# A change to a kernel

A Trainium2 kernel in raw Bass. Each change is traced through the code before it is run; then its result is given, and at the end why.

## The inputs

From the reference program:

~~~python
kernel_name = 'mk_decoder_preln_d1_seqx_r4_5d173c'
~~~

The reference program's inputs, by name, type and shape:

~~~text
x: float32 [8, 512, 256]
ctx_1024: float32 [8, 64, 256]
L0_attn_Wqa: float32 [256, 64]
L0_attn_Wqb: float32 [64, 256]
L0_attn_Wkva: float32 [256, 32]
L0_attn_Wkvb: float32 [32, 128]
L0_attn_Wout: float32 [256, 256]
L0_attn_bout: float32 [256]
L0_xattn_wq: float32 [256, 1024]
L0_xattn_wk: float32 [256, 1024]
L0_xattn_wv: float32 [256, 1024]
L0_xattn_wo: float32 [1024, 256]
L0_xattn_bo: float32 [256]
L0_xattn_w1: float32 [256, 1024]
L0_xattn_b1: float32 [1024]
L0_xattn_w2: float32 [1024, 256]
L0_xattn_b2: float32 [256]
L0_xattn_ln1_g: float32 [256]
L0_xattn_ln1_b: float32 [256]
L0_xattn_ln2_g: float32 [256]
L0_xattn_ln2_b: float32 [256]
L0_ffn_W1: float32 [1024, 256]
L0_ffn_b1: float32 [1024]
L0_ffn_W2: float32 [256, 1024]
L0_ffn_b2: float32 [256]
~~~

## The kernel

This version passes the check below. Parts that the changes do not touch are left out, as marked.

~~~python
from collections import namedtuple
from contextlib import ExitStack
import numpy as np
import concourse.bass as bass
from concourse import mybir
F32 = mybir.dt.float32
F32R = mybir.dt.float32r
BF16 = mybir.dt.bfloat16
ALU = mybir.AluOpType
ACT = mybir.ActivationFunctionType
AX_X = mybir.AxisListType.X
P = 128
B = 8
S = 512
TT = S // P
E = 256
C = E // P
H = 16
KVH = 4
G = H // KVH
D = E // H
# ... lines 22 to 24 left out
XH = 16
XD = 64
XI = XH * XD
XT = XI // P
# ... lines 29 to 34 left out
PAIRS = [(0, 0), (0, 1), (0, 2), (1, 0), (1, 1), (2, 0)]
PARTS = 3
SROWS = len(PAIRS) * D
MROWS = 3
SPLIT = 512
# ... lines 40 to 53 left out
    sums = np.zeros((XT, P, 32), np.float32)
# ... lines 55 to 65 left out
def project_programs(nc, sems, a, scr):
    with ExitStack() as ctx:
        def sb(name, shape, dt):
            return ctx.enter_context(nc.sbuf_tensor("p1_" + name, shape, dt))
# ... lines 70 to 76 stand in the diff
        NOUT = 3 * 16
        KW = KVH * D
        ident = sb("ident", [P, P], F32)
# ... lines 80 to 88 left out
        eps = sb("eps", [P, TT], F32)
        minus_half = sb("minus_half", [P, TT], F32)
        x = sb("x", [P, 2, TT, E], F32)
        stats = sb("stats", [P, 2, TT, 6], F32)
        mv = sb("mv", [P, 2, TT, 2], F32)
        var = sb("var", [P, 2, TT], F32)
        rstd = sb("rstd", [P, 2, TT], F32)
# ... lines 96 to 112 left out
        zeroed = sem("zeroed")
# ... lines 114 to 118 left out
        pool_step = sem("pool_step")
# ... lines 120 to 140 left out
        released = sem("released")
# ... lines 142 to 291 left out
        def gpsimd(pool, behind):
            def rsqrt(k):
                pool.wait_ge(stats_ready, 1)
                pool.sem_inc(stats_ready, -1)
                nc.gpsimd.tensor_tensor(var[:, k], mv[:, k, :, 1], eps[:, :], ALU.add).then_inc(pool_step, 1)
                pool.wait_ge(pool_step, 1)
                pool.sem_inc(pool_step, -1)
                nc.gpsimd.tensor_tensor(rstd[:, k], var[:, k], minus_half[:, :], ALU.pow).then_inc(rstd_ready, 1)
            def pair(ahead):
                for step in range(RING):
                    rows = P if step % UNITS < 2 else KW
                    pool.wait_ge(turned, 1)
                    pool.sem_inc(turned, -1)
                    nc.gpsimd.tensor_tensor(rot[0:rows, step], xc[0:rows, step], xs[0:rows, step], ALU.add).then_inc(rot_ready, 1)
                    if ahead and step < 2:
                        rsqrt(step)
            for k in range(2):
                rsqrt(k)
            with pool.Fori(0, B // 2 - 1):
                pair(True)
            pair(False)
# ... lines 313 to 439 left out
            pe.sem_inc(XR_free, -2)
# ... lines 441 to 471 stand in the diff
        loaded = sem("loaded")
        minus_set = sem("minus_set")
        consts_pe = sem("consts_pe")
        q_in = [[sem(f"q_in{k}_{g}") for g in range(KVH)] for k in range(2)]
        kv_in = [[sem(f"kv_in{k}_{z}") for z in range(2)] for k in range(2)]
        A_ready = sem("A_ready")
        A_free = sem("A_free")
        dve_step = sem("dve_step")
        maxima_done = sem("maxima_done")
        pool_step = sem("pool_step")
# ... lines 482 to 497 left out
        AUNITS = [(3, 0, 1), (2, 0, 1), (3, 1, 1), (2, 1, 1), (1, 0, 2), (3, 2, 1), (2, 2, 1), (3, 3, 1), (2, 3, 1),
                  (1, 2, 2), (0, 0, 4)]
        AB = 4
# ... lines 501 to 503 left out
        def place(s, turn=True):
            return s + 1 if turn and s >= TURN else s
# ... lines 506 to 530 stand in the diff
                sp.sem_inc(o_ready, -1)
                sp.dma_start(scr["o"][b, g], o[:, g % 2, :]).then_inc(o_out[g % 2], 16)
            def turn_over(done, o_group, fresh):
# ... lines 534 to 537 left out
                        load_keys(sp, b, k, g // 2)
# ... lines 539 to 545 stand in the diff
                    elif has_next:
                        maxima(1 - k, 0)
                    if g >= 1:
                        turn_over(b, g - 1, (b + 2, k, g - 1) if more else None)
                    elif not first:
# ... lines 551 to 556 stand in the diff
                else:
# ... lines 558 to 563 left out
            batch(1, 1, False, True, True)
            with sp.Fori(1, B // 2 - 1) as it:
# ... lines 566 to 580 stand in the diff
                nc.vector.tensor_copy(ident_b[:, :], ident[:, :])
                nc.vector.tensor_copy(mask_b[:, :], mask[:, S - P:S]).then_inc(consts_pe, 1)
            def maxima(g):
                for u, (i, r0, n) in enumerate(AUNITS):
                    bank, w, h = psA[(len(AUNITS) * g + u) % AB], P * (i + 1), g * G + r0
                    dve.wait_ge(A_ready, 1)
                    dve.sem_inc(A_ready, -1)
                    if n == 1:
                        nc.vector.tensor_tensor_reduce(out=bank[:, 0:w], in0=bank[:, 0:w], in1=mask[:, S - w:S], scale=1.0,
                                                       scalar=MASKED, op0=ALU.add, op1=ALU.max,
                                                       accum_out=mx[:, h, i:i + 1]).then_inc(A_free, 1)
                    else:
                        nc.vector.tensor_reduce(mx[:, h:h + n, i], bank[:, 0:n * w].rearrange("p (r k) -> p r k", r=n), AX_X,
                                                ALU.max).then_inc(A_free, 1)
            front({"constants": constants, "masks": masks})
            with dve.Fori(0, B):
# ... lines 597 to 605 stand in the diff
                                        ).then_inc(masked, 1)
            def split(g):
# ... lines 608 to 611 left out
                nc.gpsimd.tensor_copy(hi, rows).then_inc(pool_step, 1)
                pool.wait_ge(pool_step, 1)
                pool.sem_inc(pool_step, -1)
# ... lines 615 to 617 left out
                nc.gpsimd.tensor_copy(mid, mrem[:, :]).then_inc(pool_step, 1)
                pool.wait_ge(pool_step, 1)
                pool.sem_inc(pool_step, -1)
                nc.gpsimd.tensor_tensor(low, mrem[:, :], mid, ALU.subtract).then_inc(split_ready, 1)
            front({})
            weight, pieces = weight_splitter(nc, pool, stage, *split_sems, splits)
            done = [0]
            def weights(n):
                for _i in range(n):
# ... lines 627 to 633 stand in the diff
                        if j == TT - 1 and (g + AHEAD < KVH or has_next):
# ... lines 635 to 640 stand in the diff
            weights(EARLY)
            split(1)
            weights(EARLY)
            for b in range(SPLIT_BATCHES):
# ... lines 645 to 652 stand in the diff
                load_values(act, 1, 1, z)
            for i in range(2):
                act.sem_inc(o_out[i], 16)
            def out(g):
                act.wait_ge(O_ready, 1)
                act.sem_inc(O_ready, -1)
                act.wait_ge(o_out[g % 2], 16)
                act.sem_inc(o_out[g % 2], -16)
                nc.scalar.activation(o[:, g % 2, :], psO[:, :], ACT.Copy).then_inc(o_ready, 1)
            def maxima(bank, g):
                act.wait_ge(S_ready, 1)
                act.sem_inc(S_ready, -1)
                nc.scalar.activation(mrows[:, g, :], bank[0:MROWS * NG, 0:P], ACT.Copy).then_inc(exp_done, 1)
                act.drain().then_inc(m_ready, 1)
            def batch(first, has_next):
                for g in range(KVH):
                    turn = g + 1 < KVH or has_next
                    for s, (j, r0, n) in enumerate(SUNITS):
                        if turn and s == TURN:
                            maxima(psS[TURN % SB], (g + 1) % KVH)
                        w = widths[j]
# ... lines 674 to 680 stand in the diff
                        if s == OUT_AT and (g >= 1 or not first):
                            out((g - 1) % KVH)
            maxima(psS[0], 0)
            act.wait_ge(released, 1)
            act.sem_inc(released, -1)
            batch(True, True)
# ... lines 687 to 694 stand in the diff
                    pe.wait_ge(kv_in[k][g // 2], 16 * (len(PAIRS) + 1))
# ... lines 696 to 700 left out
                bank = psA[(len(AUNITS) * g + unit) % AB]
# ... lines 702 to 709 stand in the diff
            def maxima(bank, g):
                pe.wait_ge(split_ready, 1)
                pe.sem_inc(split_ready, -1)
                nc.tensor.matmul(bank[0:MROWS * NG, 0:P], msplit[:, g].rearrange("p i x -> p (i x)"), ident_b[:, :],
                                 start=True, stop=True).then_inc(S_ready, 1)
# ... lines 715 to 724 stand in the diff
                pe.wait_ge(masked, 1)
                pe.sem_inc(masked, -1)
# ... lines 727 to 734 stand in the diff
            def batch(k, first, has_next):
                used = [0 if first else WAITED - KVH * RING]
# ... lines 737 to 776 left out
            pe.wait_ge(minus_set, 1)
            pe.sem_inc(minus_set, -1)
            batch(0, True, True)
            batch(1, False, True)
            with pe.Fori(1, B // 2 - 1):
                batch(0, False, True)
# ... lines 783 to 811 stand in the diff
            units += [(S_, 1)] if t == 0 else []
            units += [(K_, t + 1, 0)] if follows else []
# ... lines 814 to 818 left out
            units += [(V_, t + 1, 0)] if follows else []
# ... lines 820 to 852 stand in the diff
        psKV = [ps(f"psKV{i}", [P, S]) for i in range(KV_BANKS)]
        psMN = [ps(f"psMN{i}", [P, S]) for i in range(MN_BANKS)]
        pools = {}
        bank = {}
# ... lines 857 to 861 left out
        const_in = sem("const_in")
        small_in = sem("small_in")
        cols_ready = sem("cols_ready")
        cols_done = sem("cols_done")
        cx_in = sem("cx_in")
        stage_in = [sem(f"stage_in{i}") for i in range(2)]
        stage_free = [sem(f"stage_free{i}") for i in range(2)]
        wo_in = sem("wo_in")
# ... lines 870 to 872 left out
        zeroed = sem("zeroed")
        pool_step = sem("pool_step")
        var_ready = sem("var_ready")
        rs_ready = sem("rs_ready")
        cn_ready = sem("cn_ready")
# ... lines 878 to 885 left out
        KV_free = sem("KV_free")
        MN_free = sem("MN_free")
# ... lines 888 to 901 left out
        n_out = [sem(f"n_out{z}") for z in range(BT)]
        rden_ready = sem("rden_ready")
        rden_out = sem("rden_out")
# ... lines 905 to 916 stand in the diff
                    if (t, z) == (NTILE - 3, BT - 1):
# ... lines 918 to 931 left out
                if t == 0:
                    sp.wait_ge(rden_ready, 1)
                    sp.sem_inc(rden_ready, -1)
                    sp.dma_start(scr["rden"].rearrange("b h t -> (b h) t"), sums[:, :]).then_inc(rden_out, 16)
                    behind["sums"]()
# ... lines 937 to 978 stand in the diff
# ... lines 979 to 983 left out
                    nc.scalar.activation(k2[:, cols], tile[:, :], ACT.Square).then_inc(KV_free, 1)
                    if i == 1:
                        act.drain().then_inc(k_ready, 1)
                elif u[0] == V_:
                    _, t, i = u
# ... lines 989 to 1011 left out
                elif u[0] == N_:
                    _, t, z, i = u
# ... lines 1014 to 1021 left out
                    nc.scalar.activation(nh[:, z, 2 * i:2 * i + 2, :].rearrange("p t n -> p (t n)"), tile[:, :],
# ... lines 1023 to 1029 stand in the diff
                dve.sem_inc(step, -1)
            def heads(x):
# ... lines 1032 to 1044 left out
            def ternary(tile, i, cc, nn):
# ... lines 1046 to 1048 left out
                nc.vector.engine_nop().then_inc(MN_free, 1)
                nc.vector.tensor_scalar(nthr[:, :], thr[:, :], -0.5, None, ALU.mult)
                stepped(nc.vector.tensor_scalar(half[:, :], thr[:, :], 0.5, None, ALU.mult))
                stepped(nc.vector.tensor_scalar(tern, stage[i], nthr[:, 0:1], None, ALU.is_lt))
# ... lines 1053 to 1071 stand in the diff
                last = nc.vector.tensor_scalar(cx[:, t, :], cx[:, t, :], mv[:, t, 0:1], rstd[:, t:t + 1], ALU.subtract, ALU.mult)
            last.then_inc(cn_ready, 1)
            for u in units:
# ... lines 1075 to 1080 left out
                                            ).then_inc(cn_parts, 1)
# ... lines 1082 to 1087 stand in the diff
                    if i == 0 and q == 0:
# ... lines 1089 to 1091 left out
                        nc.vector.tensor_tensor(wol[:, :, :], wo[:, :, :], woh[:, :, :].bitcast(F32), ALU.subtract).then_inc(wo_parts, 1)
                    dve.wait_ge(ternT_ready, 1)
                    dve.sem_inc(ternT_ready, -1)
                    if i == 0:
                        dst, src = w["t1"][:, :, 2 * q * P:(2 * q + 2) * P], tile[:, :].rearrange("p (c n) -> p c n", c=C)
                    else:
                        dst, src = w["t2"][:, 2 * q:2 * q + 2, :], tile[:, :].rearrange("p (t n) -> p t n", t=2)
# ... lines 1099 to 1110 left out
                elif u[0] == N_:
# ... lines 1112 to 1124 left out
                    if t == 0 and (z, i) == (1, 3):
                        dve.wait_ge(sums_in, 16)
                        dve.sem_inc(sums_in, -16)
# ... lines 1128 to 1155 stand in the diff
                        pe.sem_inc(cn_parts, -C)
# ... lines 1157 to 1213 left out
                if u in behind:
                    if u == (M_, NTILE - 1, 0, 1):
                        pe.wait_ge(KV_free, KV_BANKS)
                        pe.sem_inc(KV_free, -KV_BANKS)
                    behind[u]()
            pe.wait_ge(MN_free, MN_BANKS)
            pe.sem_inc(MN_free, -MN_BANKS)
# ... lines 1221 to 1232 stand in the diff
        Stage = namedtuple("Stage", "name kind first pair")
# ... lines 1234 to 1240 left out
        S_PAIR, A_PAIR = 0, 1
# ... lines 1242 to 1280 stand in the diff
        sums = psY[2 * S_PAIR]
        const_in = sem("const_in")
# ... lines 1283 to 1295 left out
        pool_step = sem("pool_step")
# ... lines 1297 to 1968 left out
                def close():
                    stage, m = held.pop(0)
                    finish(stage, m)
                    if stage is MLP and m == 0:
                        attention_rows()
                    transposes(finished, (stage.name, m))
# ... lines 1975 to 2005 left out
def decoder_block(nc, a, out):
    def dram(name, shape, dt=F32):
        return nc.dram_tensor(name, shape, dt).ap()
    scr = {"q": dram("q_parts", [3, D, B, H, S], BF16), "k": dram("k_parts", [3, B, D, KVH, S], BF16),
# ... lines 2010 to 2058 stand in the diff
    w = {name: (sb(name + "_hi", [P, k, n], F32R), sb(name + "_lo", [P, k, n], F32R))
# ... lines 2060 to 2063 left out
    vectors = (("bout", "L0_attn_bout", C), ("ln1_g", "L0_xattn_ln1_g", C), ("ln1_b", "L0_xattn_ln1_b", C),
# ... lines 2065 to 2067 left out
    w["all_columns"] = sb("columns", [P, w["ncols"]], F32)
    w["vectors"] = []
    at = 0
# ... lines 2071 to 2078 left out
def split_list(a, w, cw):
    some = SPLIT // P
    selectors = [(a["selectors"][t:t + some].rearrange("t p m -> p t m"), w["spread_sel"][:, t:t + some, :], None)
                 for t in range(0, XT, some)]
    def piece(at, n):
        return slice(at, min(at + SPLIT, n))
    return selectors + [(a[source][c * P:(c + 1) * P, piece(at, hi.shape[2])], hi[:, c, piece(at, hi.shape[2])], lo[:, c, piece(at, hi.shape[2])])
            for source, (hi, lo) in (("L0_xattn_wk", cw["wk"]), ("L0_xattn_wv", cw["wv"]),
                                     ("L0_attn_Wout", w["wout"]), ("L0_xattn_w1", w["w1"]), ("L0_xattn_w2", w["w2"]),
                                     ("L0_xattn_wq", w["wq"]))
            for c in range(hi.shape[1]) for at in range(0, hi.shape[2], SPLIT)]
def weight_splitter(nc, pool, stage, stage_in, hi_done, lo_done, splits):
    def staged(i):
        shape = splits[i][0].shape
# ... lines 2093 to 2098 left out
        _, hi, lo = splits[i]
# ... lines 2100 to 2137 left out
~~~

## The check

Each version is built for the chip and then run in the instruction-level simulator with its race detector on. The run must end, and the outputs must be finite and agree with the reference within bounds. A version can fail by a data race, a semaphore race, a deadlock, NaN or inf, wrong values, a read of memory that it has not written, or a refusal by the build. The simulator fills memory that was never written with NaN and refuses most reads of bytes that still belong to an earlier tile.

## Change 1, to the kernel above

~~~diff
--- before.py
+++ after.py
@@ -70,7 +70,7 @@
         def ps(name, shape):
             return ctx.enter_context(nc.psum_tensor("p1_" + name, shape, F32))
         def sem(name):
-            return sems.enter_context(nc.semaphore("p1_" + name))
+            return sems.new("p1_" + name)
         UNITS = 3
         RING = 2 * UNITS
         T0_AT = 3
@@ -441,31 +441,35 @@
         return Programs(sync, gpsimd, scalar, vector, tensor), released
 def attend_programs(nc, sems, a, scr, splits, split_sems, released):
     with ExitStack() as ctx:
-        def sb(name, shape, dt):
-            return ctx.enter_context(nc.sbuf_tensor("p2_" + name, shape, dt))
+        def sb(name, shape, dt, side="left"):
+            return ctx.enter_context(nc.sbuf_tensor("p2_" + name, shape, dt, side=side))
         def ps(name, shape):
             return ctx.enter_context(nc.psum_tensor("p2_" + name, shape, F32))
         def sem(name):
-            return sems.enter_context(nc.semaphore("p2_" + name))
+            return sems.new("p2_" + name)
         AHEAD = 2
         NG = G * TT
         widths = [S - P * j for j in range(TT)]
         starts = [G * sum(widths[:j]) for j in range(TT)]
-        probs = sb("probs", [P, 2, G * sum(widths)], F32)
-        o = sb("o", [P, 2, S], F32)
+        stage = [sb(f"stage{i}", [P, SPLIT], F32, "right") for i in range(2)]
+        qs_0 = sb("qs0", [P, H, S], BF16, "right")
+        ks_0 = sb("ks0", [P, KVH, S], BF16, "right")
+        v_0 = sb("v0", [P, KVH, TT, 2 * D], F32, "right")
+        probs_0 = sb("probs0", [P, G * sum(widths)], F32)
+        qs = [qs_0, sb("qs1", [P, H, S], BF16)]
+        ks = [ks_0, sb("ks1", [P, KVH, S], BF16)]
+        v = [v_0, sb("v1", [P, KVH, TT, 2 * D], F32)]
         ident = sb("ident", [P, P], F32)
         ident_b = sb("ident_b", [P, P], BF16)
         SB = 3
         mask = sb("mask", [P, S], F32)
         mask_b = sb("mask_b", [P, P], BF16)
-        qs = sb("qs", [P, 2, H, S], BF16)
-        ks = sb("ks", [P, 2, KVH, S], BF16)
-        v = sb("v", [P, 2, KVH, TT, 2 * D], F32)
         mx = sb("mx", [P, H, TT], F32)
         mrem = sb("mrem", [P, NG], F32)
         msplit = sb("msplit", [P, KVH, MROWS, NG], BF16)
         mrows = sb("mrows", [MROWS * NG, KVH, P], BF16)
-        stage = [sb(f"stage{i}", [P, SPLIT], F32) for i in range(2)]
+        probs = [probs_0, sb("probs1", [P, G * sum(widths)], F32)]
+        o = sb("o", [P, 2, S], F32)
         psA = [ps(f"psA{i}", [P, S]) for i in range(4)]
         psS = [ps(f"psS{i}", [P, S]) for i in range(SB)]
         psO = ps("psO", [P, S])
@@ -506,25 +510,25 @@
         def load_keys(queue, b, k, z):
             two = slice(z * KVH // 2, (z + 1) * KVH // 2)
             for row, (_, pk) in enumerate(PAIRS):
-                queue.dma_start(ks[row * D:(row + 1) * D, k, two].rearrange("p g t -> p (g t)"),
+                queue.dma_start(ks[k][row * D:(row + 1) * D, two].rearrange("p g t -> p (g t)"),
                                 scr["k"][pk, b, :, two].rearrange("d g t -> d (g t)")).then_inc(kv_in[k][z], 16)
         def load_values(queue, b, k, z):
             two = slice(z * KVH // 2, (z + 1) * KVH // 2)
-            queue.dma_start(v[:, k, two].rearrange("p g t n -> p (g t n)"),
+            queue.dma_start(v[k][:, two].rearrange("p g t n -> p (g t n)"),
                             scr["v"][b].rearrange("p (z n) -> p z n", z=2)[:, z]).then_inc(kv_in[k][z], 16)
-        def sync(sp, front):
+        def sync(sp, behind, front):
             def constants():
                 for dst, src in ((ident[:, :], a["ident"]), (mask[:, S - P:S], a["mask"])):
                     sp.dma_start(dst, src).then_inc(loaded, 16)
             def load_queries(b, k, g):
                 heads = slice(g * G, (g + 1) * G)
                 for row, (pq, _) in enumerate(PAIRS):
-                    sp.dma_start(qs[row * D:(row + 1) * D, k, heads, :].rearrange("p h t -> p (h t)"),
+                    sp.dma_start(qs[k][row * D:(row + 1) * D, heads, :].rearrange("p h t -> p (h t)"),
                                  scr["q"][pq, :, b, heads, :].rearrange("d h t -> d (h t)")).then_inc(q_in[k][g], 16)
             def maxima(k, g):
                 sp.wait_ge(m_ready, 1)
                 sp.sem_inc(m_ready, -1)
-                sp.dma_start(qs[SROWS:SROWS + MROWS, k, g * G:(g + 1) * G, :].rearrange("i h t -> i (h t)"), mrows[:, g, :]
+                sp.dma_start(qs[k][SROWS:SROWS + MROWS, g * G:(g + 1) * G, :].rearrange("i h t -> i (h t)"), mrows[:, g, :]
                              ).then_inc(m_in[g], 16)
             def store(b, g):
                 sp.wait_ge(o_ready, 1)
@@ -539,7 +543,7 @@
                 store(done, o_group)
                 if fresh is not None and g % 2 == 1:
                     load_values(sp, b, k, g // 2)
-            def batch(b, k, first, more, has_next):
+            def batch(b, k, first, more, has_next, behind={}):
                 for g in range(KVH):
                     if g + 1 < KVH:
                         maxima(k, g + 1)
@@ -551,6 +555,8 @@
                         turn_over(b - 1, KVH - 1, (b + 1, 1 - k, KVH - 1) if has_next else None)
                     if first and g + 1 < KVH:
                         load_queries(1, 1, g + 1)
+                    if g in behind:
+                        behind[g]()
             def first_batch(n):
                 if n < KVH:
                     load_queries(0, 0, n)
@@ -566,15 +572,17 @@
                 for k in range(2):
                     batch(2 * it + k, k, False, True, True)
             batch(B - 2, 0, False, False, True)
-            batch(B - 1, 1, False, False, False)
+            batch(B - 1, 1, False, False, False, behind)
             store(B - 1, KVH - 1)
             for i in range(2):
                 sp.wait_ge(o_out[i], 16)
                 sp.sem_inc(o_out[i], -16)
-        def vector(dve, front):
+        def vector(dve, behind, front):
             def constants():
                 nc.vector.memset(mask[:, 0:S - P], 0.0)
-                nc.vector.memset(ks[SROWS:P, :, :, :], -1.0).then_inc(minus_set, 1)
+                for k in range(2):
+                    last = nc.vector.memset(ks[k][SROWS:P, :, :], -1.0)
+                last.then_inc(minus_set, 1)
             def masks():
                 dve.wait_ge(loaded, 2 * 16)
                 dve.sem_inc(loaded, -(2 * 16))
@@ -597,9 +605,9 @@
                 for g in range(KVH):
                     maxima(g)
                     nc.vector.engine_nop().then_inc(maxima_done, 1)
-        def gpsimd(pool, front):
+        def gpsimd(pool, behind, front):
             def causal(g, j):
-                square = probs[:, g % 2, starts[j]:starts[j] + G * widths[j]].rearrange("p (r q) -> p r q", r=G)[:, :, 0:P]
+                square = probs[g % 2][:, starts[j]:starts[j] + G * widths[j]].rearrange("p (r q) -> p r q", r=G)[:, :, 0:P]
                 pool.wait_ge(tile_done, 1)
                 pool.sem_inc(tile_done, -1)
                 nc.gpsimd.affine_select(square, square, [[0, G], [1, P]], ALU.is_ge, 0.0, base=0, channel_multiplier=-1
@@ -627,7 +635,7 @@
                     if done[0] < pieces:
                         weight(done[0])
                         done[0] += 1
-            def batch(has_next, some):
+            def batch(has_next, some, behind={}):
                 for g in range(KVH):
                     for j in range(TT):
                         causal(g, j)
@@ -635,6 +643,8 @@
                             split((g + AHEAD) % KVH)
                         if j in (0, TT - 1):
                             weights(some)
+                        if (g, j) in behind:
+                            behind[g, j]()
             split(0)
             pool.wait_ge(released, 1)
             pool.sem_inc(released, -1)
@@ -645,8 +655,8 @@
                 batch(True, 1)
             with pool.Fori(SPLIT_BATCHES, B - 1):
                 batch(True, 0)
-            batch(False, 0)
-        def scalar(act, front):
+            batch(False, 0, behind)
+        def scalar(act, behind, front):
             front({})
             for z in range(2):
                 load_keys(act, 1, 1, z)
@@ -674,7 +684,7 @@
                         at = starts[j] + r0 * w
                         act.wait_ge(S_ready, 1)
                         act.sem_inc(S_ready, -1)
-                        nc.scalar.activation(probs[:, g % 2, at:at + n * w], psS[place(s, turn) % SB][:, 0:n * w], ACT.Exp,
+                        nc.scalar.activation(probs[g % 2][:, at:at + n * w], psS[place(s, turn) % SB][:, 0:n * w], ACT.Exp,
                                              scale=SCALE).then_inc(exp_done, 1)
                         if s in LAST:
                             act.drain().then_inc(tile_done, 1)
@@ -687,8 +697,9 @@
             with act.Fori(1, B - 1):
                 batch(False, True)
             batch(False, False)
+            behind()
             out(KVH - 1)
-        def tensor(pe, front):
+        def tensor(pe, behind, front):
             def score_rows(k, g, unit):
                 i, r0, n = AUNITS[unit]
                 if unit == 0 and g % 2 == 0:
@@ -702,8 +713,8 @@
                 pe.wait_ge(A_free, 1)
                 pe.sem_inc(A_free, -1)
                 for z in range(n):
-                    last = nc.tensor.matmul(bank[:, z * w:(z + 1) * w], qs[0:SROWS, k, g * G + r0 + z, i * P:(i + 1) * P],
-                                            ks[0:SROWS, k, g, 0:w], start=True, stop=(n == 1))
+                    last = nc.tensor.matmul(bank[:, z * w:(z + 1) * w], qs[k][0:SROWS, g * G + r0 + z, i * P:(i + 1) * P],
+                                            ks[k][0:SROWS, g, 0:w], start=True, stop=(n == 1))
                     if n > 1:
                         last = nc.tensor.matmul(bank[:, z * w + i * P:(z + 1) * w], ident_b[:, :], mask_b[:, :], start=False, stop=True)
                 last.then_inc(A_ready, 1)
@@ -715,10 +726,10 @@
             def score_cols(bank, k, g, s):
                 j, r0, n = SUNITS[s]
                 w = widths[j]
-                key = ks[0:SROWS + MROWS, k, g, j * P:(j + 1) * P]
+                key = ks[k][0:SROWS + MROWS, g, j * P:(j + 1) * P]
                 for z in range(n):
                     h = g * G + r0 + z
-                    last = nc.tensor.matmul(bank[:, z * w:(z + 1) * w], key, qs[0:SROWS + MROWS, k, h, j * P:S],
+                    last = nc.tensor.matmul(bank[:, z * w:(z + 1) * w], key, qs[k][0:SROWS + MROWS, h, j * P:S],
                                             start=True, stop=True)
                 last.then_inc(S_ready, 1)
             def values(k, g, j):
@@ -727,8 +738,8 @@
                 w = widths[j]
                 for r in range(G):
                     at = starts[j] + r * w
-                    last = nc.tensor.matmul(psO[32 * r:32 * r + 32, j * P:S], v[:, k, g, j, :],
-                                            probs[:, g % 2, at:at + w], start=(j == 0), stop=(j == TT - 1))
+                    last = nc.tensor.matmul(psO[32 * r:32 * r + 32, j * P:S], v[k][:, g, j, :],
+                                            probs[g % 2][:, at:at + w], start=(j == 0), stop=(j == TT - 1))
                 if j == TT - 1:
                     last.then_inc(O_ready, 1)
             WAITED = KVH * RING - SB
@@ -783,29 +794,30 @@
                 batch(1, False, True)
             batch(0, False, True)
             left = batch(1, False, False)
+            pe.wait_ge(A_free, 4)
+            pe.sem_inc(A_free, -4)
+            behind()
             pe.wait_ge(exp_done, left)
             pe.sem_inc(exp_done, -left)
             for j in range(TT):
                 values(1, KVH - 1, j)
-            pe.wait_ge(A_free, 4)
-            pe.sem_inc(A_free, -4)
         return Programs(sync, gpsimd, scalar, vector, tensor)
 def prepare_programs(nc, sems, a, scr, w, cw):
     with ExitStack() as ctx:
-        def sb(name, shape, dt):
-            return ctx.enter_context(nc.sbuf_tensor("p3_" + name, shape, dt))
+        def sb(name, shape, dt, side="left"):
+            return ctx.enter_context(nc.sbuf_tensor("p3_" + name, shape, dt, side=side))
         def ps(name, shape):
             return ctx.enter_context(nc.psum_tensor("p3_" + name, shape, F32))
         def sem(name):
-            return sems.enter_context(nc.semaphore("p3_" + name))
+            return sems.again("p3_" + name)
         BT = P // CTX
         NTILE = B // BT
         WN = 2048
         KV_BANKS, MN_BANKS = 3, 5
         KINDS = "CKVSTMN"
         C_, K_, V_, S_, T_, M_, N_ = KINDS
-        units = [(C_, c) for c in range(C)] + [(S_, 0)]
-        units += [(K_, 0, 0), (K_, 0, 1), (V_, 0, 0), (V_, 0, 1)] + [(T_, 0, q) for q in range(4)]
+        ahead = [(C_, c) for c in range(C)]
+        units = ahead + [(K_, 0, 0), (K_, 0, 1), (S_, 0), (V_, 0, 0), (V_, 0, 1)] + [(T_, 0, q) for q in range(4)]
         for t in range(NTILE):
             follows = t + 1 < NTILE
             units += [(M_, t, 0, 0), (M_, t, 0, 1)]
@@ -820,33 +832,33 @@
             units += [(N_, t, 1, 0), (N_, t, 1, 1)]
             units += [(V_, t + 1, 1)] if follows else []
             units += [(N_, t, 1, 2), (N_, t, 1, 3)]
-        cx = sb("cx", [P, NTILE, E], F32)
-        wo = sb("wo", [P, XT, E], F32)
-        cnh, cnl = sb("cnh", [P, C, NTILE * P], F32R), sb("cnl", [P, C, NTILE * P], F32R)
-        ident = sb("ident", [P, P], F32)
-        ones = sb("ones", [P, P], F32)
+        cx = sb("cx", [P, NTILE, E], F32, "right")
+        wo = sb("wo", [P, XT, E], F32, "right")
+        cnh, cnl = sb("cnh", [P, C, NTILE * P], F32R, "right"), sb("cnl", [P, C, NTILE * P], F32R, "right")
+        ident = sb("ident", [P, P], F32, "right")
+        ones = sb("ones", [P, P], F32, "right")
+        vecs = sb("vecs", [w["ncols"], P], F32, "right")
+        k2 = sb("k2", [P, XI], F32, "right")
+        cnT = k2[:, :].rearrange("p (c n) -> p c n", c=C)
+        eps = sb("eps", [P, NTILE], F32, "right")
+        mhalf = sb("mhalf", [P, XH], F32, "right")
+        stats = sb("stats", [P, NTILE, 6], F32, "right")
+        mv = sb("mv", [P, NTILE, 2], F32, "right")
+        var = sb("var", [P, NTILE], F32, "right")
+        rstd = sb("rstd", [P, NTILE], F32, "right")
+        nh = sb("nh", [P, BT, XT, E], F32R)
+        nl = sb("nl", [P, BT, XT, E], F32R)
+        sums = sb("sums", [B * H, S], F32)
         abs_sum = sb("abs_sum", [P, 2], F32)
         thr = sb("thr", [P, 1], F32)
         half = sb("half", [P, 1], F32)
         nthr = sb("nthr", [P, 1], F32)
-        vecs = sb("vecs", [w["ncols"], P], F32)
-        sums = sb("sums", [B * H, S], F32)
-        eps = sb("eps", [P, NTILE], F32)
-        mhalf = sb("mhalf", [P, XH], F32)
-        stats = sb("stats", [P, NTILE, 6], F32)
-        mv = sb("mv", [P, NTILE, 2], F32)
-        var = sb("var", [P, NTILE], F32)
-        rstd = sb("rstd", [P, NTILE], F32)
         k = sb("k", [P, 2, XI], F32)
         v = sb("v", [P, 2, XI], F32)
-        k2 = sb("k2", [P, XI], F32)
-        cnT = k2[:, :].rearrange("p (c n) -> p c n", c=C)
         n2 = sb("n2", [P, XH], F32)
         rn = sb("rn", [P, XH], F32)
         woh, wol = sb("woh", [P, XT, E], F32R), sb("wol", [P, XT, E], F32R)
         bdh, bdl = sb("bdh", [P, XT, P], F32R), sb("bdl", [P, XT, P], F32R)
-        nh = sb("nh", [P, BT, XT, E], F32R)
-        nl = sb("nl", [P, BT, XT, E], F32R)
         stage = [nh[:, i].bitcast(F32).rearrange("p t n -> p (t n)") for i in range(2)]
         absw = nl[:, 0].bitcast(F32).rearrange("p t n -> p (t n)")
         tern = nl[:, 1].bitcast(F32).rearrange("p t n -> p (t n)")
@@ -905,12 +917,17 @@
         context_free = sem("context_free")
         terns = [(a["L0_ffn_W1"].rearrange("(c p) n -> p c n", p=P), FT, E),
                  (a["L0_ffn_W2"].rearrange("(c p) n -> p c n", p=P), C, FT * P)]
-        def sync(sp, behind):
-            sp.dma_start(cx[:, :, :], a["ctx_1024"].rearrange("(t b) s f -> (b s) t f", b=BT)).then_inc(cx_in, 16)
-            for i, (src, cc, _) in enumerate(terns):
-                sp.dma_start(stage[i].rearrange("p (c n) -> p c n", c=cc), src).then_inc(stage_in[i], 16)
-                if i == 0:
-                    sp.dma_start(wo[:, :, :], a["L0_xattn_wo"].rearrange("(c p) n -> p c n", p=P)).then_inc(wo_in, 16)
+        def sync(sp, behind, front):
+            def context():
+                sp.dma_start(cx[:, :, :], a["ctx_1024"].rearrange("(t b) s f -> (b s) t f", b=BT)).then_inc(cx_in, 16)
+                sp.dma_start(ident[:, :], a["ident"]).then_inc(const_in, 16)
+                for name, at, n in w["vectors"]:
+                    sp.dma_start(vecs[at:at + n, :], a[name].rearrange("(c p) -> c p", p=P)).then_inc(small_in, 16)
+                sp.dma_start(wo[:, :, :], a["L0_xattn_wo"].rearrange("(c p) n -> p c n", p=P)).then_inc(wo_in, 16)
+            def ternary_weights():
+                for i, (src, cc, _) in enumerate(terns):
+                    sp.dma_start(stage[i].rearrange("p (c n) -> p c n", c=cc), src).then_inc(stage_in[i], 16)
+            front({0: context, KVH - 1: ternary_weights})
             sp.dma_start(sums[:, :], scr["o"].rearrange("b g (r x) t -> (b g r) x t", r=G)[:, D, :]).then_inc(sums_in, 16)
             for t in range(NTILE):
                 for z in range(BT):
@@ -937,42 +954,43 @@
             for z in range(BT):
                 sp.wait_ge(n_out[z], 32)
                 sp.sem_inc(n_out[z], -32)
-        def gpsimd(pool, behind):
-            pool.wait_ge(var_ready, 1)
-            pool.sem_inc(var_ready, -1)
-            nc.gpsimd.tensor_tensor(var[:, :], mv[:, :, 1], eps[:, :], ALU.add).then_inc(pool_step, 1)
-            pool.wait_ge(pool_step, 1)
-            pool.sem_inc(pool_step, -1)
-            nc.gpsimd.tensor_tensor(rstd[:, :], var[:, :], mhalf[:, 0:NTILE], ALU.pow).then_inc(rs_ready, 1)
+        def gpsimd(pool, behind, front):
+            def context():
+                pool.wait_ge(var_ready, 1)
+                pool.sem_inc(var_ready, -1)
+                nc.gpsimd.tensor_tensor(var[:, :], mv[:, :, 1], eps[:, :], ALU.add).then_inc(pool_step, 1)
+                pool.wait_ge(pool_step, 1)
+                pool.sem_inc(pool_step, -1)
+                nc.gpsimd.tensor_tensor(rstd[:, :], var[:, :], mhalf[:, 0:NTILE], ALU.pow).then_inc(rs_ready, 1)
+            front({(2, 0): context})
             with pool.Fori(0, NTILE):
                 pool.wait_ge(n2_ready, 1)
                 pool.sem_inc(n2_ready, -1)
                 nc.gpsimd.tensor_tensor(rn[:, :], n2[:, :], mhalf[:, :], ALU.pow).then_inc(rn_ready, 1)
-        def scalar(act, behind):
-            act.dma_start(ident[:, :], a["ident"]).then_inc(const_in, 16)
-            for name, at, n in w["vectors"]:
-                act.dma_start(vecs[at:at + n, :], a[name].rearrange("(c p) -> c p", p=P)).then_inc(small_in, 16)
+        def scalar(act, behind, front):
             def absolute(i):
                 act.wait_ge(stage_in[i], 16)
                 act.sem_inc(stage_in[i], -16)
                 nc.scalar.activation(absw, stage[i], ACT.Abs, accum_out=abs_sum[:, i:i + 1]).then_inc(sum_pe, 1)
-            absolute(0)
-            act.wait_ge(cols_ready, 1)
-            act.sem_inc(cols_ready, -1)
-            nc.scalar.activation(w["all_columns"][:, :], psMN[MN_BANKS - 1][:, 0:w["ncols"]], ACT.Copy).then_inc(cols_done, 1)
-            act.wait_ge(cols_done, 1)
-            act.sem_inc(cols_done, -1)
-            for u in units:
-                tile = bank[u][0]
-                if u[0] == C_:
-                    c = u[1]
+            def context():
+                act.wait_ge(cols_ready, 1)
+                act.sem_inc(cols_ready, -1)
+                nc.scalar.activation(w["all_columns"][:, :], psKV[KV_BANKS - 1][:, 0:w["ncols"]], ACT.Copy).then_inc(cols_done, 1)
+                act.wait_ge(cols_done, 1)
+                act.sem_inc(cols_done, -1)
+                for u in ahead:
+                    tile, c = bank[u][0], u[1]
                     act.wait_ge(C_ready, 1)
                     act.sem_inc(C_ready, -1)
                     nc.scalar.activation(cnh[:, c, :], tile[:, :], ACT.Identity, bias=w["ln1_b"][:, c:c + 1], scale=w["ln1_g"][:, c:c + 1])
                     nc.scalar.activation(cnT[:, c, :], tile[:, :], ACT.Identity, bias=w["ln1_b"][:, c:c + 1],
                                          scale=w["ln1_g"][:, c:c + 1]).then_inc(cnT_done, 1)
                     act.drain().then_inc(KV_free, 1)
-                elif u[0] == K_:
+            front(context)
+            absolute(0)
+            for u in units[len(ahead):]:
+                tile = bank[u][0]
+                if u[0] == K_:
                     _, t, i = u
                     cols = slice(i * S, (i + 1) * S)
                     act.wait_ge(KV_ready, 1)
@@ -1023,7 +1041,7 @@
                                          ACT.Copy).then_inc(nh_ready, 1)
                 if u in behind:
                     behind[u]()
-        def vector(dve, behind):
+        def vector(dve, behind, front):
             def stepped(instruction):
                 instruction.then_inc(step, 1)
                 dve.wait_ge(step, 1)
@@ -1053,19 +1071,18 @@
                 nc.vector.scalar_tensor_tensor(out=tern, in0=stage[i], scalar=half[:, 0:1], in1=tern,
                                                op0=ALU.is_gt, op1=ALU.subtract).then_inc(tern_ready, 1)
                 nc.vector.engine_nop().then_inc(stage_free[i], 1)
+            front()
+            dve.wait_ge(cx_in, 16)
+            dve.sem_inc(cx_in, -16)
             nc.vector.memset(ones[:, :], 1.0).then_inc(ones_set, 1)
             nc.vector.memset(eps[:, :], EPS)
             nc.vector.memset(mhalf[:, :], -0.5)
-            dve.wait_ge(cx_in, 16)
-            dve.sem_inc(cx_in, -16)
             for t in range(NTILE):
                 last = nc.vector.bn_stats(stats[:, t], cx[:, t, :])
             stepped(last)
             for t in range(NTILE):
                 last = nc.vector.bn_aggr(mv[:, t, :], stats[:, t])
             last.then_inc(var_ready, 1)
-            nc.vector.memset(bdh[:, :, :].bitcast(F32), 0.0)
-            nc.vector.memset(bdl[:, :, :].bitcast(F32), 0.0).then_inc(zeroed, 1)
             dve.wait_ge(rs_ready, 1)
             dve.sem_inc(rs_ready, -1)
             for t in range(NTILE):
@@ -1082,6 +1099,8 @@
                 elif u[0] == S_:
                     ternary(tile, u[1], *terns[u[1]][1:])
                     if u[1] == 0:
+                        nc.vector.memset(bdh[:, :, :].bitcast(F32), 0.0)
+                        nc.vector.memset(bdl[:, :, :].bitcast(F32), 0.0).then_inc(zeroed, 1)
                         key_norms(0)
                 elif u[0] == T_:
                     _, i, q = u
@@ -1128,28 +1147,29 @@
                         nc.vector.reciprocal(sums[:, :], sums[:, :]).then_inc(rden_ready, 1)
                 if u in behind:
                     behind[u]()
-        def tensor(pe, behind):
-            pe.wait_ge(const_in, 16)
-            pe.sem_inc(const_in, -16)
-            pe.wait_ge(small_in, 16 * len(w["vectors"]))
-            pe.sem_inc(small_in, -(16 * len(w["vectors"])))
-            nc.tensor.transpose(psMN[MN_BANKS - 1][:, 0:w["ncols"]], vecs[0:w["ncols"], :], ident[0:w["ncols"], 0:w["ncols"]]
-                                ).then_inc(cols_ready, 1)
-            for u in units:
-                tile, wait = bank[u]
-                if wait:
-                    free = KV_free if u[0] in (C_, K_, V_) else MN_free
-                    pe.wait_ge(free, 1)
-                    pe.sem_inc(free, -1)
-                if u[0] == C_:
-                    c = u[1]
-                    if c == 0:
-                        pe.wait_ge(cn_ready, 1)
-                        pe.sem_inc(cn_ready, -1)
+        def tensor(pe, behind, front):
+            def context():
+                pe.wait_ge(const_in, 16)
+                pe.sem_inc(const_in, -16)
+                pe.wait_ge(small_in, 16 * len(w["vectors"]))
+                pe.sem_inc(small_in, -(16 * len(w["vectors"])))
+                nc.tensor.transpose(psKV[KV_BANKS - 1][:, 0:w["ncols"]], vecs[0:w["ncols"], :], ident[0:w["ncols"], 0:w["ncols"]]
+                                    ).then_inc(cols_ready, 1)
+                pe.wait_ge(cn_ready, 1)
+                pe.sem_inc(cn_ready, -1)
+                for u in ahead:
+                    tile, c = bank[u][0], u[1]
                     for t in range(NTILE):
                         last = nc.tensor.transpose(tile[:, t * P:(t + 1) * P], cx[:, t, c * P:(c + 1) * P], ident[:, :])
                     last.then_inc(C_ready, 1)
-                elif u[0] in (K_, V_):
+            front(context)
+            for u in units[len(ahead):]:
+                tile, wait = bank[u]
+                if wait:
+                    free = KV_free if u[0] in (K_, V_) else MN_free
+                    pe.wait_ge(free, 1)
+                    pe.sem_inc(free, -1)
+                if u[0] in (K_, V_):
                     kind, t, i = u
                     if u == (K_, 0, 0):
                         pe.wait_ge(cn_parts, C)
@@ -1221,12 +1241,12 @@
         return Programs(sync, gpsimd, scalar, vector, tensor)
 def mix_programs(nc, sems, a, scr, w, out):
     with ExitStack() as ctx:
-        def sb(name, shape, dt):
-            return ctx.enter_context(nc.sbuf_tensor("p4_" + name, shape, dt))
+        def sb(name, shape, dt, side="left"):
+            return ctx.enter_context(nc.sbuf_tensor("p4_" + name, shape, dt, side=side))
         def ps(name, shape):
             return ctx.enter_context(nc.psum_tensor("p4_" + name, shape, F32))
         def sem(name):
-            return sems.enter_context(nc.semaphore("p4_" + name))
+            return sems.again("p4_" + name)
         LAG = 3
         SQ = 4
         Q, M, X, T = "query", "mlp", "cross", "ternary"
@@ -1242,39 +1262,40 @@
         TB = P // 32
         def place(stage, m):
             return (stage.first + m) % LAG
-        def four_rows(name):
-            return sb(name, [P, TT, E], F32)
+        def four_rows(name, side="left"):
+            return sb(name, [P, TT, E], F32, side)
+        oh = sb("oh", [P, C, S], F32R, "right")
+        o = sb("o", [P, C, S], F32, "right")
+        ol = sb("ol", [P, C, S], F32R, "right")
+        ident = sb("ident", [P, P], F32, "right")
+        select = sb("select", [P, XT, 32], F32, "right")
+        n2 = sb("n2", [P, P], F32, "right")
+        rh, rs = sb("rh", [P, P], F32R, "right"), sb("rs", [P, S], F32R, "right")
+        eps = sb("eps", [P, TT], F32, "right")
+        mhalf = sb("mhalf", [P, TT], F32, "right")
+        signs = sb("signs", [P, 4], F32, "right")
+        minus = signs[:, 0:1]
+        stats = sb("stats", [P, TT, 6], F32, "right")
+        mv1, mv2, mv3 = (sb(f"mv{i}", [P, TT, 2], F32, "right") for i in (1, 2, 3))
+        var1, var2, var3 = (sb(f"var{i}", [P, TT], F32, "right") for i in (1, 2, 3))
+        rstd1, rstd2, rstd3 = (sb(f"rstd{i}", [P, TT], F32, "right") for i in (1, 2, 3))
+        both1 = sb("both1", [P, TT], F32, "right")
+        x1b = four_rows("x1b", "right")
+        hl = sb("hl", [P, LAG, S], F32R, "right")
         xin = four_rows("xin")
         biases = sb("biases", [P, 4, E], F32)
         x1, z = four_rows("x1"), four_rows("z")
         feat = sb("feat", [P, C, S], F32)
         fh, fl = sb("fh", [P, C, S], F32R), sb("fl", [P, C, S], F32R)
         q0 = four_rows("q0")
-        oh = sb("oh", [P, C, S], F32R)
-        o = sb("o", [P, C, S], F32)
-        ol = sb("ol", [P, C, S], F32R)
-        ident = sb("ident", [P, P], F32)
-        eps = sb("eps", [P, TT], F32)
-        mhalf = sb("mhalf", [P, TT], F32)
-        select = sb("select", [P, XT, 32], F32)
-        signs = sb("signs", [P, 4], F32)
-        minus = signs[:, 0:1]
-        stats = sb("stats", [P, TT, 6], F32)
-        mv1, mv2, mv3 = (sb(f"mv{i}", [P, TT, 2], F32) for i in (1, 2, 3))
-        var1, var2, var3 = (sb(f"var{i}", [P, TT], F32) for i in (1, 2, 3))
-        rstd1, rstd2, rstd3 = (sb(f"rstd{i}", [P, TT], F32) for i in (1, 2, 3))
-        both1 = sb("both1", [P, TT], F32)
-        n2 = sb("n2", [P, P], F32)
-        rh, rs = sb("rh", [P, P], F32R), sb("rs", [P, S], F32R)
-        x1b, base = four_rows("x1b"), four_rows("base")
+        bh, bl = sb("bh", [P, C, S], F32R), sb("bl", [P, C, S], F32R)
+        th, tl = sb("th", [P, C, S], F32R), sb("tl", [P, C, S], F32R)
+        nw = [sb(f"n{i}", [P, XT, E], F32R) for i in range(2)]
+        base, x2 = four_rows("base"), four_rows("x2")
         q = sb("q", [P, XT, S], F32)
         sq = sb("sq", [P, SQ, S], F32)
         h = sb("h", [P, LAG, S], F32)
-        hh, hl = sb("hh", [P, LAG, S], F32R), sb("hl", [P, LAG, S], F32R)
-        x2 = four_rows("x2")
-        bh, bl = sb("bh", [P, C, S], F32R), sb("bl", [P, C, S], F32R)
-        th, tl = sb("th", [P, C, S], F32R), sb("tl", [P, C, S], F32R)
-        nw = [sb(f"n{i}", [P, XT, E], F32R) for i in range(2)]
+        hh = sb("hh", [P, LAG, S], F32R)
         psY_2, psY_3, psT = ps("psY2", [P, S]), ps("psY3", [P, S]), ps("psT", [P, S])
         psG = [ps(f"psG{i}", [P, S]) for i in range(LAG)]
         psY = [ps("psY0", [P, S]), ps("psY1", [P, S]), psY_2, psY_3]
@@ -2010,49 +2031,70 @@
            "v": dram("v_ones", [B, P, KVH * TT * 2 * D]), "o": dram("o_sums", [B, KVH, P, S]),
            "rden": dram("rden", [B, H, S]), "n": dram("n_parts", [B, 2, P, XT * E])}
     with ExitStack() as ctx:
-        signals = ctx.enter_context(ExitStack())
-        project, released = project_programs(nc, signals, a, scr)
+        sems = Semaphores(nc, ctx)
+        project, released = project_programs(nc, sems, a, scr)
         w = mixing_weights(nc, ctx)
         stage_in = [ctx.enter_context(nc.semaphore(f"split_stage_in{i}")) for i in range(2)]
         split_sems = (stage_in, *(ctx.enter_context(nc.semaphore(f"split_{part}_done")) for part in ("hi", "lo")))
         with ExitStack() as until_n:
             cw = context_weights(nc, until_n)
-            attend = attend_programs(nc, signals, a, scr, split_list(a, w, cw), split_sems, released)
-            with nc.Block() as block:
-                @block.sync
-                def _(sp):
-                    attend.sync(sp, lambda behind: project.sync(sp, behind))
-                @block.gpsimd
-                def _(pool):
-                    attend.gpsimd(pool, lambda behind: project.gpsimd(pool, behind))
-                @block.scalar
-                def _(act):
-                    attend.scalar(act, lambda behind: project.scalar(act, behind))
-                @block.vector
-                def _(dve):
-                    attend.vector(dve, lambda behind: project.vector(dve, behind))
-                @block.tensor
-                def _(pe):
-                    attend.tensor(pe, lambda behind: project.tensor(pe, behind))
-            signals.close()
-            prepare = prepare_programs(nc, ctx, a, scr, w, cw)
-        mix = mix_programs(nc, ctx, a, scr, w, out)
+            attend = attend_programs(nc, sems, a, scr, split_list(a, w, cw), split_sems, released)
+            prepare = prepare_programs(nc, sems, a, scr, w, cw)
+        mix = mix_programs(nc, sems, a, scr, w, out)
         with nc.Block() as block:
             @block.sync
             def _(sp):
-                mix.sync(sp, lambda behind: prepare.sync(sp, behind))
+                def first(behind):
+                    project.sync(sp, behind)
+                def second(behind):
+                    attend.sync(sp, behind, first)
+                def third(behind):
+                    prepare.sync(sp, behind, second)
+                mix.sync(sp, third)
             @block.gpsimd
             def _(pool):
-                mix.gpsimd(pool, lambda behind: prepare.gpsimd(pool, behind))
+                def first(behind):
+                    project.gpsimd(pool, behind)
+                def second(behind):
+                    attend.gpsimd(pool, behind, first)
+                def third(behind):
+                    prepare.gpsimd(pool, behind, second)
+                mix.gpsimd(pool, third)
             @block.scalar
             def _(act):
-                mix.scalar(act, lambda behind: prepare.scalar(act, behind))
+                def first(behind):
+                    project.scalar(act, behind)
+                def second(behind):
+                    attend.scalar(act, behind, first)
+                def third(behind):
+                    prepare.scalar(act, behind, second)
+                mix.scalar(act, third)
             @block.vector
             def _(dve):
-                mix.vector(dve, lambda behind: prepare.vector(dve, behind))
+                def first(behind):
+                    project.vector(dve, behind)
+                def second():
+                    attend.vector(dve, {}, first)
+                def third(behind):
+                    prepare.vector(dve, behind, second)
+                mix.vector(dve, third)
             @block.tensor
             def _(pe):
-                mix.tensor(pe, lambda behind: prepare.tensor(pe, behind))
+                def first(behind):
+                    project.tensor(pe, behind)
+                def second(behind):
+                    attend.tensor(pe, behind, first)
+                def third(behind):
+                    prepare.tensor(pe, behind, second)
+                mix.tensor(pe, third)
+class Semaphores:
+    def __init__(self, nc, ctx):
+        self.nc, self.ctx, self.done = nc, ctx, []
+    def new(self, name):
+        self.done.append(self.ctx.enter_context(self.nc.semaphore(name)))
+        return self.done[-1]
+    def again(self, name):
+        return self.done.pop(0) if self.done else self.ctx.enter_context(self.nc.semaphore(name))
 def mixing_weights(nc, ctx):
     def sb(name, shape, dt):
         return ctx.enter_context(nc.sbuf_tensor("w_" + name, shape, dt))
~~~

### Trace

1. The diff, in order.
   - `sem` now uses `sems.new` (phases 1 and 2) and `sems.again` (phases 3 and 4).
   - Phase 2 SBUF is laid out anew: `stage`, `qs_0`, `ks_0`, `v_0` on the right; `probs_0`, `qs1`, `ks1`, `v1`, small tiles, `probs1`, `o` on the left.
   - Phase 2 indices become `qs[k]`, `ks[k]`, `v[k]`, `probs[g % 2]`. The `ks` memset is split in two.
   - Phase 2 gets `behind` hooks: SP by g, Pool by (g, j), ACT and PE near the end. The PE wait `A_free` 4 moves up.
   - Phase 3: the unit order is K, K, S. SBUF is laid out anew. Prologues move into `context` and `ternary_weights`. The columns use `psKV[2]`. The `bdh`/`bdl` memsets move into the first S_ unit.
   - Phase 4: SBUF is laid out anew.
   - The first `nc.Block()` disappears; all four phases share one block.

2. Memset of `ks`. Two memsets on rows 96..127, the increment on the second. DVE is strict FIFO, so `minus_set` covers both. Rows 96..98 are later overwritten only by the `maxima` DMAs. Closed.

3. Right side, in bytes. Phase 2: 4096 + 16384 + 4096 + 2048 = 26624. Phase 3: `cx` 4096, `wo` 8192, `cnh`/`cnl` 8192, `ident`, `ones`, `vecs` 1536, `k2` 4096, small tiles under 300: about 26400. It stays inside `stage` and the buffers of k = 0. Could `cx` land while batch 6 still reads? In batch 7, g = 0 passes `turn_over(b - 1, KVH - 1, ...)`, whose `store` waits `o_ready`; that follows `O_ready` of the last values of batch 6. `qs_0`, `ks_0` and `v_0` are then finished. Closed by that wait.

4. `stage` of phase 2 under `cx`. Pool ends the splits in earlier batches, and the later `causal` calls feed `masked`, which PE takes before values. The splitter's own waits are left out. Nothing printed speaks against it.

5. Ternary loads at g = 3. `stage[0]` and `stage[1]` cover left bytes 0..16383, inside `probs_0` (0..20479). `turn_over(7, 2, None)` has waited for group 2's output, and group 3 uses `probs[1]`. Closed.

6. Does the Pool hook at (2, 0) deadlock? Pool waits `var_ready`; DVE needs `cx_in` and the end of its maxima. With AHEAD = 2 the last score rows are issued during group 1, ahead of the group 2 work. SP issues `cx` at g = 0. DVE then waits `rs_ready`, PE waits `cn_ready` after its batch. No cycle.

7. PSUM. `psKV[0..2]` take the banks of `psA0..2`. PE waits `A_free` 4 before `behind()`, so DVE has left them. Columns go to bank 2, and the third KV unit K(0,0) probably uses that bank without a wait. PE waits `cn_parts` C first; that follows `cnT_done`, which ACT issues after `cols_done`. Ordered. The MN banks are written only after the final values.

8. K before S. DVE's `key_norms(0)` sits behind the ternary work; ACT runs `absolute(0)` then K, K; PE runs K, K, S. `absolute(0)` waits only for `stage_in[0]`, and PE's K, K wait for nothing that comes after it, so this causes no deadlock.

9. Left side of phase 2, in bytes: `probs0` 0..20480, `qs1` to 36864, `ks1` to 40960, `v1` to 43008, `ident` to 43520, `ident_b` to 43776, `mask` to 45824, `mask_b` to 46080, `mx` to 46336, `mrem` to 46400, `msplit` (4*3*16*2 = 384) to 46784, `mrows` to 47808, `probs1` to 68288, `o` to 72384. So `o[:, 0]` is 68288..70336 and `o[:, 1]` is 70336..72384.

10. Left side of phase 3, from the same base after `cw`: `nh` to 16384, `nl` to 32768, `sums` to 34816, four small tiles to between 34836 and 34944, `k` to about 43136, `v` to about 51328, `n2`/`rn` to about 51456, `woh` to about 59648, `wol` to about 67840, `bdh` to about 71936, `bdl` to about 76032. Padding moves this by about 100 bytes. `bdh` covers `o[:, 0]` and most of `o[:, 1]`; `bdl` covers its tail.

11. Is `memset(bdh)` ordered after the last read of `o`? That read is the DMA of `store(B - 1, KVH - 1)`, g = 3, source `o[:, 1]`, completion `o_out[1]`. Only SP waits for it, in the closing loop of `attend.sync`; ACT's last `out` takes the earlier completion.
    - The DVE chain to the memset: `ternary` of S_ 0, behind PE's sum over `abs_sum`, behind `sum_pe` from ACT's `absolute(0)`, behind ACT's `out(3)`.
    - `absolute(0)` waits `stage_in[0]`, whose DMA SP issues at the g = 3 hook, before `store(B - 1, 3)`.
    - The next SP signal printed for DVE is `sums_in`, waited at `(z, i) == (1, 3)`, much later.
    So ACT's write of `o` is ordered before the memset, but the DMA's read is not.

12. Could queue order close it? The Trainium skill's DMA page says DMAs of one issuing engine do not complete in order and that the completion semaphore is the ordering a kernel has. Here the needed DMA is also issued later than the one waited on. In time the memset is likely microseconds late, but no semaphore carries the order. The barrier between the two blocks supplied it before.

13. Do the omitted lines close it? DVE lines of `ternary` and of the C_ unit are left out, as are PE's S waits. SP's printed prologue gives no other signal between `o_out` and `sums_in`, so such a wait would have no printed source.

14. Semaphore reuse. `again` pops phase 1 semaphores first, oldest first. Whether phase 3 outruns that list depends on left-out declarations. Its first names (`const_in`, `small_in`, `cx_in`) replace phase 1 ones long drained. Undecided, lesser.

15. Early phase 2 writes beside phase 1, such as the `ks1` memset at left offset 36864, depend on sizes left out. A possible second overlap of the same kind.

16. Forecast: hooks, PSUM and the right side are well guarded. The `bdh`/`bdl` memsets over `o[:, 1]`, still being read by the last output store, have no ordering semaphore. A data race is the expected first failure; a semaphore race from reuse comes second.

Verdict before the run: it fails with a data race (chance of passing: 32 in 100).

### Result

The version failed with a data race.

~~~text
RaceCondition: Single-core race (core 0)
WRITE(p3_bdh) without proper synchronization with prior op READ(p2_o) that updates None to 16, but this WRITE only waited on None >= 0 since its last clear or decrement (256 increments before that are not counted). The prior op is SDMA packets on HWDGE queue of SP (qSPDynamicHW) engines 0,1,2,3,4,5,6,7,8,9,10,11,12,13,14,15 (#465 on engine 0).
Prior Instruction I-898 :  SP DMACopy out=[dt.float32@o_sums_set+2031616:[[512, 128], [1, 512]]] in=[dt.float32@p2_o_set+512:[[1024, 128], [1, 512]]] queue=qSPDynamicHW mode=Copy oob_is_err=True cce_op=AluOpType.bypass single_packet=False ant_dge_precooked=True  update:S[p2_o_out1]+=16
Current Instruction I-4151 : DVE Memset out=[dt.float32@p3_bdh_set:[[1024, 128], [1, 1024]]] mode=Const constant=0 
  Fil
~~~

## Trying a fix

Step 11 found it: I-898 is `store(B - 1, KVH - 1)` (2031616 = 31 * 65536; source +512 is `o[:, 1]`), and I-4151 is `memset(bdh)`. DVE needs SP's closing `o_out` waits; `sums_in` follows them, so its wait must precede both memsets, including `bdl`.

~~~diff
--- before.py
+++ after.py
@@ -1100,4 +1100,6 @@
                     ternary(tile, u[1], *terns[u[1]][1:])
                     if u[1] == 0:
+                        dve.wait_ge(sums_in, 16)
+                        dve.sem_inc(sums_in, -16)
                         nc.vector.memset(bdh[:, :, :].bitcast(F32), 0.0)
                         nc.vector.memset(bdl[:, :, :].bitcast(F32), 0.0).then_inc(zeroed, 1)
@@ -1143,6 +1145,4 @@
                         normalise_keys(t + 1)
                     if t == 0 and (z, i) == (1, 3):
-                        dve.wait_ge(sums_in, 16)
-                        dve.sem_inc(sums_in, -16)
                         nc.vector.reciprocal(sums[:, :], sums[:, :]).then_inc(rden_ready, 1)
                 if u in behind:
~~~

SP issues the `sums` DMA only after both `o_out` waits, so `sums_in` at 16 carries the end of the output stores to DVE. One wait and one decrement move; the count and `reciprocal` keep their order. SP needs nothing from the memsets to issue that DMA, so no cycle appears. The remaining risk is a later fault that the first one hid, such as semaphore reuse or phase 4's new layout. Chance of passing: 70 in 100.

The patched version passed the check.

The run confirms that the moved wait orders both memsets behind the output stores; the patched version was not run on a chip. It cures the fault. It also holds DVE for the `sums` load itself, which the memsets do not need, and so gives up that load's overlap with DVE's work between the memsets and `(1, 3)`. "must precede both memsets" is too strong: a separate SP signal after the `o_out` waits would carry the order too.

## Why change 1 failed

The rule comes from the Trainium skill's DMA page: a DMA's data counts as moved only after its full completion semaphore, so an engine that overwrites the DMA's source needs an order from the end of the DMA's reads: from that completion, or from that of a later DMA on all of the same rings, where a later packet's write comes after an earlier packet's read. Before the change, SP's closing `o_out` waits and then the end of the first `nc.Block()` separated the phases. On a chip no semaphore in the failing version orders the memset behind that store's read either, so zeros could be stored into `scr["o"]` (not run).

The trace in hindsight. The forecast of a data race was right. Steps 9 to 11 decided it, and they hold: the offsets, then the store whose completion only SP awaits. The offsets 68288, 72384, 67840 and 71936 recount correctly.

Step 11 names only the last store. DVE does not await the completion of `store(B - 1, 2)` from `o[:, 0]` either, but SP issues that store before the ternary loads. Where both use the same rings, as their 128 partitions suggest, `stage_in[0]` at 16 already covers its read. The patch covers its completion too, since SP issues the `sums` load after both `o_out` waits.

Steps 4, 11 and 13 leaned on left-out splitter, `ternary` and PE lines. Step 2 has one false sentence: the `maxima` DMAs write rows 96..98 of `qs[k]`, not of `ks[k]`, whose rows keep the -1.0 in the printed lines of phase 2. Step 7 guessed a bank, and step 6 assumed the order of PE's score rows. In step 12, "likely microseconds late" was a guess about time. The patched version settles for the checker the doubts of steps 14 and 15, since it keeps the semaphore reuse and the early phase 2 writes.

To carry over. When a block boundary between phases is removed and their SBUF overlaps, list every access to the old buffers that may still be in flight and follow an order from its end to each first write of those bytes. For a DMA that SP or ACT issues, that end is shown by its completion semaphore or by the completion of a later DMA on all of the same rings. A wait on an earlier-issued load does not cover a later store.
